# A change to a kernel

A Trainium2 kernel in raw Bass. Each change is traced through the code before it is run; then its result is given, and at the end why.

## The inputs

From the reference program:

~~~python
kernel_name = 'mk_flamingo_gated_d1_seqx_r8_6d6b5d'
~~~

The reference program's inputs, by name, type and shape:

~~~text
x: float32 [4, 256, 256]
ctx_1024: float32 [4, 256, 128]
g_xattn: float32 [1]
g_ffn: float32 [1]
L0_xattn_Wq: float32 [128, 128]
L0_xattn_bq: float32 [128]
L0_xattn_Wk: float32 [128, 128]
L0_xattn_bk: float32 [128]
L0_ffn_rw1: float32 [256, 128]
L0_ffn_rw2: float32 [128, 8]
L0_ffn_w1: float32 [8, 256, 1024]
L0_ffn_b1: float32 [8, 1024]
L0_ffn_w2: float32 [8, 1024, 256]
L0_ffn_b2: float32 [8, 256]
~~~

## The kernel

This version passes the check below. Parts that the changes do not touch are left out, as marked.

~~~python
import concourse.bass as bass
from concourse import mybir
from contextlib import ExitStack
P = 128
B, L, D = 4, 256, 256
C = 128
TOK = B * L
T = TOK // P
N_EXP, HID, TOPK = 8, 1024, 2
DC = D // P
HC = HID // P
RH = 128
EPS = 1e-5
BLOCKS = (TOPK * TOK + N_EXP + N_EXP * (P - 1)) // P
SLOTS = 1 << (BLOCKS * P - 1).bit_length()
ROWS_X = 1 + TOK + N_EXP
ZERO_TOKEN = 1 + TOK
SECOND = 2 * TOK
ROWS_Y = SECOND + TOK + 1
SKIP = 8 * TOK
# ... lines 21 to 25 left out
CAT = 2 * N_EXP + 1
PARTS_A, PARTS_B = (0, 0, 0, 1, 1, 2), (0, 1, 2, 0, 1, 0)
KCAT = len(PARTS_A) * CAT
# ... lines 29 to 35 left out
C_DUM = C_TOK + TOPK * T
# ... lines 37 to 40 left out
def flamingo_moe_kernel(nc, x, ctx_in, g_x, g_f, Wq, bq, Wk, bk, rw1, rw2, w1, b1, w2, b2, consts, out):
    F32, F16, BF16, I32 = mybir.dt.float32, mybir.dt.float16, mybir.dt.bfloat16, mybir.dt.int32
# ... lines 43 to 46 left out
    with ctx:
        def sb(name, shape, dt):
            return ctx.enter_context(nc.sbuf_tensor(name, shape, dt))
        def sem(name):
            return ctx.enter_context(nc.semaphore(name))
        x_table = nc.dram_tensor("x_table", [ROWS_X, 2 * D], F16, kind="Internal").ap()
        y_table = nc.dram_tensor("y_table", [ROWS_Y, D], F32, kind="Internal").ap()
        w_table = nc.dram_tensor("w_table", [ROWS_Y, 1], F32, kind="Internal").ap()
        w_hi = sb("w_hi", [P, QUARTERS, QW], F16)
# ... lines 56 to 63 left out
        w1f_hi = [w1f[:, u, 0, :].bitcast(F16).rearrange("p (d n) -> p d n", d=DC) for u in range(2)]
# ... lines 65 to 71 left out
        cfT = sb("cfT", [P, TOK], F32)
        qT = sb("qT", [P, TOK], F32)
        kT = sb("kT", [P, TOK], F32)
        prob = sb("prob", [P, 2, 2, L], F32)
        probT = sb("probT", [P, 2, 2, L], F32)
        lnT = sb("lnT", [P, 2, 2, L], F32)
        split = [v[:, :].bitcast(F16).rearrange("p (u j n) -> p u j n", u=2, j=2)[:, u]
                 for v in (cfT, probT[:, :, :, :].rearrange("p a b n -> p (a b n)")) for u in range(2)]
# ... lines 80 to 86 stand in the diff
            lnx_flat[:, 2 * D * b:2 * D * b + 2 * D].rearrange("p (c n) -> p c n", c=2) for b in (2, 3)]
        diag = qT[:, :].rearrange("p (b j n) -> p b j n", b=B, j=2)
        cf_flat = cf[:, :, :].rearrange("p t n -> p (t n)")
# ... lines 90 to 96 left out
        cb = sb("cb", [KCAT, D], F32)
# ... lines 98 to 111 left out
        ident16 = sb("ident16", [P, P], F16)
        identb = sb("identb", [P, P], BF16)
        upper16 = sb("upper16", [P, P], F16)
        ones16 = sb("ones16", [P, P], F16)
        iota16 = sb("iota16", [P, P], F16)
        col0 = sb("col0", [P, P], F16)
        te = [P, T, N_EXP]
        TE = T * N_EXP
        wprod = qT[:, 4 * L - 4 * TE:4 * L - 2 * TE].rearrange("p (k t e) -> p k t e", k=TOPK, t=T)
        dcat = qT[:, 4 * L - 2 * TE:4 * L].rearrange("p (k t e) -> p k t e", k=TOPK, t=T)
        elg = sb("elg", te, F32)
        top = sb("top", [P, TOPK, T], F32)
        E16 = sb("E16", [P, TOPK, T, N_EXP], F16)
        M16 = sb("M16", [P, 2 * T - 1, N_EXP], F16)
        tot = sb("tot", [P, TOPK, N_EXP], F32)
# ... lines 127 to 130 left out
        dumb = sb("dumb", [P, N_EXP], F16)
        oh = lnT[:, :, :, :].rearrange("p a b n -> p (a b n)").bitcast(F16)
        REST = BLOCKS - N_EXP
        oh_first = oh[:, 0:TOPK * TE].rearrange("p (k t e) -> p k t e", k=TOPK, t=T)
        oh_rest = lnx_flat[:, 6 * D:7 * D].bitcast(F16)[:, 0:TOPK * T * REST].rearrange("p (k n) -> p k n", n=REST)
        Etok = sb("Etok", [P, TOPK, T, N_EXP], F16)
        ltok = sb("ltok", [P, TOPK, T], F32)
        ohr = prob[:, :, :, :].rearrange("p a b n -> p (a b n)").bitcast(F16).rearrange(
            "p (k n) -> p k n", n=P)
        eb = sb("eb", [P, BLOCKS], I32)
# ... lines 141 to 148 left out
        held_v = sb("held_v", [P, 1], F32)
        warm = sb("warm", [P, 3], F32)
        z = sb("z", [P, T], F32)
        wk = sb("wk", [P, TOPK, T], F32)
        act_f = sb("act_f", [P, TOPK, N_EXP], F32)
        cat = sb("cat", [P, T, CAT], F32)
        catT = kT[:, 0:4 * P].bitcast(BF16)[0:KCAT, :]
        cb_rest, cat_rest = qT[0:KCAT, 0:D], qT[:, 0:T * CAT].rearrange("p (t e) -> p t e", t=T)
        cb_parts = [qT[0:KCAT, D + P * n:D + P * n + P].bitcast(BF16) for n in range(3)]
        cb_wide = qT[0:KCAT, D + 3 * P:D + 5 * P].bitcast(BF16)
        cb_split = cb_wide[:, 0:D]
        cat_split = lnx_flat[:, 4 * D:4 * D + T * KCAT // 2].bitcast(BF16).rearrange("p (t e) -> p t e", t=T)
        zeros = lnx_flat[:, 7 * D:8 * D]
        owner = prob[:, :, :, :].rearrange("p a b n -> p (a b n)").bitcast(F16).rearrange("p (u t n) -> p u t n", u=2, t=T)
# ... lines 163 to 165 left out
        xg = probT[:, :, :, :].rearrange("p a b n -> p (a b n)").bitcast(F16).rearrange(
            "p (u n) -> p u n", u=4)
        xT = cfT[:, 0:2 * D].bitcast(F16).rearrange("p (u n) -> p u n", u=2)
        h_hi = cf[:, :, :].rearrange("p t n -> p (t n)").bitcast(F16).rearrange(
# ... lines 170 to 172 left out
        ysb = lnx_flat[:, 0:4 * D].rearrange("p (u n) -> p u n", u=4)
        yw_hi = [ysb[:, 2 + u, 0:P].bitcast(F16) for u in range(2)]
        yw_lo = [ysb[:, 2 + u, P:D].bitcast(BF16) for u in range(2)]
        bank = [ctx.enter_context(nc.psum_tensor(f"bank{i}", [P, 512], F32)) for i in range(8)]
# ... lines 177 to 181 left out
        pick = scratch[:, at:at + TOPK * T].rearrange("p (k t) -> p k t", k=TOPK)
        slot, r_i = [scratch[:, at + n * TOPK * T:at + (n + 1) * TOPK * T].bitcast(I32) for n in (1, 2)]
        r_f = scratch[:, at + 3 * TOPK * T:at + 4 * TOPK * T]
        second = scratch[:, 4 * TE:5 * TE].rearrange("p (t e) -> p t e", t=T)
        sprod = scratch[:, 6 * TE:8 * TE].rearrange("p (k t e) -> p k t e", k=TOPK, t=T)
        aside = [bank[2 + u][:, 2 * P:4 * P] for u in range(2)]
        tile_of = [aside[1 - u][:, 0:T] for u in range(2)]
        ident = cst[:, C_ID:C_ID + P]
        desc = cst[:, C_DESC:C_DESC + N_EXP]
        lt = cst[:, C_LT:C_LT + N_EXP * (N_EXP + 1)].rearrange("p (a b) -> p a b", a=N_EXP)
        thr = cst[:, C_THR:C_THR + N_EXP]
        eend = cst[:, C_END:C_END + N_EXP]
        iota_b = cst[:, C_BLK:C_BLK + BLOCKS]
        tokp1 = cst[:, C_TOK:C_TOK + TOPK * T].rearrange("p (k t) -> p k t", k=TOPK)
        dcode = cst[:, C_DUM:C_DUM + N_EXP]
        tile_base = cst[:, C_TILE:C_TILE + T]
        in_part = [cst[0:KCAT, C_PART + n:C_PART + n + 1] for n in range(3)]
        in_cst, in_ctx, in_wqk, in_bqk, in_gate = [
            sem(n) for n in ("in_cst", "in_ctx", "in_wqk", "in_bqk", "in_gate")]
        in_x = [sem("in_x0"), sem("in_x1")]
        in_router, in_bias = sem("in_router"), sem("in_bias")
        in_w = [sem(f"in_w{r}") for r in range(RING)]
        hi_ready, lo_pool, lo_dve = sem("hi_ready"), sem("lo_pool"), sem("lo_dve")
        v_step = sem("v_step")
        small_ready, zero_ready, zero_sent = sem("small_ready"), sem("zero_ready"), sem("zero_sent")
        filler_ready = sem("filler_ready")
        var_ready, std_ready = sem("var_ready"), sem("std_ready")
        tg_ready = sem("tg_ready")
        tr_w, tr_ctx = sem("tr_w"), sem("tr_ctx")
        wT_ready, ctxT_a, ctxT_v = sem("wT_ready"), sem("ctxT_a"), sem("ctxT_v")
        q_done, k_done, q_ready, k_ready = sem("q_done"), sem("k_done"), sem("q_ready"), sem("k_ready")
        rinv_ready = sem("rinv_ready")
        energy, max_ready, exp_ready, prob_ready = sem("energy"), sem("max_ready"), sem("exp_ready"), sem("prob_ready")
        tr_ln, tr_p, probT_ready = sem("tr_ln"), sem("tr_p"), sem("probT_ready")
        lnT_v, lnT_a = sem("lnT_v"), sem("lnT_a")
        mixed, x2_ready, xn_ready = sem("mixed"), sem("x2_ready"), sem("xn_ready")
        tr_xn, xnT_ready, xnT_v, rh_done, rh_ready, logits = sem("tr_xn"), sem("xnT_ready"), sem("xnT_v"), sem("rh_done"), sem("rh_ready"), sem("logits")
        high_ready, split_ready = sem("high_ready"), sem("split_ready")
        table_sent = [sem("table_sent0"), sem("table_sent1")]
        choice_ready, counted, onehot_ready, rest_ready, codes_done, index_ready, eb_ready = [
            sem(n) for n in ("choice_ready", "counted", "onehot_ready", "rest_ready", "codes_done", "index_ready",
                             "eb_ready")]
        yidx_ready = sem("yidx_ready")
        elg_ready, hh_ready, hi_pool = sem("elg_ready"), sem("hh_ready"), sem("hi_pool")
        w1_fetched = [sem("w1_fetched0"), sem("w1_fetched1")]
        gcol_ready, ycol_ready = sem("gcol_ready"), sem("ycol_ready")
        gathered = [sem(f"gathered{s}") for s in range(4)]
        used_ready = sem("used_ready")
        scattered = [sem(f"scattered{s}") for s in range(4)]
        tr_x, xT_ready, h_done, gelu_done, h_ready, y_done, y_ready = [
            sem(n) for n in ("tr_x", "xT_ready", "h_done", "gelu_done", "h_ready", "y_done", "y_ready")]
# ... lines 233 to 238 stand in the diff
        first_scaled, first_added, both_added, all_added = [
            sem(n) for n in ("first_scaled", "first_added", "both_added", "all_added")]
        in_y = [[sem(f"in_y{k}_{q}") for q in range(T // 2)] for k in range(TOPK)]
# ... lines 242 to 257 left out
        JN = BLOCKS // 2
        LEAST = (TOPK * TOK + N_EXP + P - 1) // P
        LEAST_LAST, LEAST_ODD = (LEAST - 1) // 2, LEAST // 2
        def count(engine, col, least, most):
            return engine.value_load(used_i[0:1, col:col + 1], min_val=0, max_val=most - least) + least
        def last_pair(engine):
            return count(engine, 0, LEAST_LAST, JN - 1)
        def odd_blocks(engine):
            return count(engine, 1, LEAST_ODD, JN)
        def used_blocks(engine):
            return count(engine, 2, LEAST, BLOCKS)
        OUT_BANK = (2, 3, 6, 7)
        FOUR = 4
        NS = N_EXP
        JS = NS // 2
        def static(i):
            return isinstance(i, int) and i < NS
# ... lines 275 to 294 left out
        def _(sp):
            sp.dma_start(cst[:, :], consts).then_inc(in_cst, 16)
            sp.dma_start(cf[:, :, :], ctx_in.rearrange("b (p j) c -> p b j c", p=P)).then_inc(in_ctx, 16)
            for h in range(2):
                sp.dma_start(xs[:, 4 * h:4 * h + 4, :],
                             x[2 * h:2 * h + 2, :, :].rearrange("b (p j) n -> p b j n", p=P)).then_inc(in_x[h], 16)
            sp.dma_start(b1r, b1.rearrange("e (c p) -> (e c) p", p=P)).then_inc(in_bias, 16)
            sp.dma_start(rw1_s[:, :, :], rw1.rearrange("(d p) n -> p d n", p=P)).then_inc(in_router, 16)
            sp.dma_start(rw2_s[:, :], rw2).then_inc(in_router, 16)
            for q in range(QUARTERS):
                if q >= RING:
                    sp.wait_ge(*high_done(q - RING))
                    sp.wait_ge(*low_done(q - RING))
                if q == 16:
                    sp.wait_ge(gathered[0], 16)
# ... lines 310 to 316 left out
                sp.dma_start(dst, src).then_inc(in_w[q % RING], 16)
            sp.wait_ge(zero_ready, 2)
            for g in range(len(PARTS_B)):
                sp.dma_start(cb[CAT * g + N_EXP:CAT * g + 2 * N_EXP, :], b2).then_inc(in_cb, 16)
            def fetch_w1(j, u):
                e = sp.value_load(eb[0:1, bass.ds(2 * j + u, 1)], min_val=0, max_val=N_EXP - 1)
                if not isinstance(j, int) or j > JS:
                    sp.wait_ge(h_done, 4 * j + 2 * u - 2)
                for h in range(2):
                    sp.dma_start(w1f[:, u, h, :].bitcast(I32).unsqueeze(1),
                                 w1_words[h][:, bass.ds(e, 1), 0:QW]).then_inc(w1_fetched[u], 16)
            sp.wait_ge(eb_ready, 1)
            wait_weights(sp, QUARTERS - 3)
            fetch_w1(JS, 0)
# ... lines 331 to 339 stand in the diff
                sp.dma_start(cb[CAT * g:CAT * g + N_EXP, :],
                             y_table[ZERO_TOKEN:ZERO_TOKEN + N_EXP, :]).then_inc(in_cb, 16)
            with sp.Fori(JS + 3, JN - 1) as j:
                with sp.If(j < jl):
                    for u in range(2):
                        fetch_w1(j, u)
            for u in range(2):
                fetch_w1(jl, u)
            wait_weights(sp, QUARTERS - 1)
# ... lines 349 to 355 stand in the diff
            for q in range(T // 2):
                sp.wait_ge(out_ready, q + 1)
                sp.dma_start(out.rearrange("b (p j) n -> p b j n", p=P)[:, q, :, :],
                             y_in[:, 2 * q:2 * q + 2, :]).then_inc(out_sent, 16)
            sp.wait_ge(out_sent, 16 * (T // 2))
        @block.gpsimd
        def _(pool):
            wait = pool.wait_ge
            def lows(a, b):
                for q in range(a, b):
                    if by_dve(q):
                        continue
                    wait(*high_done(q))
# ... lines 369 to 372 left out
            def own(a, b):
                for q in range(a, b):
                    wait(in_w[q % RING], 16 * (q // RING + 1))
                    nc.gpsimd.tensor_copy(w_hi[:, q, :], stage[:, q % RING, :]).then_inc(hi_pool, 1)
                    lows(q, q + 1)
            def token_low(b):
                wait(high_ready, b + 1)
# ... lines 380 to 384 left out
            def gather(i, u):
# ... lines 386 to 388 left out
                else:
                    nc.gpsimd.tensor_copy(gcol[:, s:s + 1], gidx[:, bass.ds(i, 1)]).then_inc(gcol_ready, 1)
                    wait(gcol_ready, i - NS + 1)
                    hold(NS + 2 + u)
                    rows = gcol[:, s:s + 1]
                nc.gpsimd.indirect_dma_start(
                    out=xg[:, s, :], out_offset=None, in_=x_table,
                    in_offset=bass.IndirectOffsetOnAxis(ap=rows, axis=0)).then_inc(gathered[s], 16)
            def refill(i, u, freed, landed):
                wait(tr_x, freed + 1)
                wait(gathered[xg_slot(i, u)], landed)
                gather(i, u)
            def put(i, u):
# ... lines 402 to 404 left out
                else:
                    nc.gpsimd.tensor_copy(ycol[:, u:u + 1], yidx[:, bass.ds(i, 1)]).then_inc(ycol_ready, 1)
                    wait(ycol_ready, i - NS + 1)
                    rows = ycol[:, u:u + 1]
                wait(y_ready, i + 1)
                hold(i if static(i) else NS + u)
                nc.gpsimd.indirect_dma_start(
                    out=y_table, out_offset=bass.IndirectOffsetOnAxis(ap=rows, axis=0),
# ... lines 413 to 420 left out
            wait(index_ready, 1)
            wait(zero_sent, 32)
            for u in range(2):
                wait(table_sent[u], 32)
# ... lines 425 to 431 left out
            wait(yidx_ready, 1)
# ... lines 433 to 439 left out
            wait(index_ready, 2)
# ... lines 441 to 445 left out
            def pair(j):
                for u in range(2):
                    refill(2 * j + 2 + u, u, 2 * j + u, 16 * (j - 1))
                    put(2 * j - 2 + u, u)
            pool.wait_ge(used_ready, 1)
            jl, odd, used = last_pair(pool), odd_blocks(pool), used_blocks(pool)
            pair(JS)
            nc.gpsimd.memset(zeros, 0.0).then_inc(zeros_ready, 1)
            nc.gpsimd.memset(w_slot[:, :], 0.0).then_inc(zeros_ready, 1)
# ... lines 455 to 471 stand in the diff
                    out=w_slot[:, u:u + 1], out_offset=None, in_=w_table,
                    in_offset=bass.IndirectOffsetOnAxis(ap=last_row[:, u:u + 1], axis=0), bounds_check=ROWS_Y - 1,
                    oob_is_err=False).then_inc(in_w_slot, 16)
            pair(JS + 3)
            for u in range(2):
                nc.gpsimd.indirect_dma_start(
                    out=y_table, out_offset=bass.IndirectOffsetOnAxis(ap=last_row[:, u:u + 1], axis=0),
                    in_=zeros, in_offset=None, bounds_check=ROWS_Y - 1, oob_is_err=False).then_inc(zeros_sent, 16)
            with pool.Fori(JS + 4, JN - 1) as j:
                with pool.If(j < jl):
                    pair(j)
            put(2 * jl - 2, 0)
            with pool.If(2 * jl + 1 < used):
                put(2 * jl - 1, 1)
            for q in range(T // 2):
                wait(first_scaled, q + 1)
# ... lines 488 to 490 left out
        def _(act):
# ... lines 492 to 497 left out
                    act.wait_ge(in_w[q % RING], 16 * (q // RING + 1))
                    nc.scalar.activation(w_hi[:, q, :], stage[:, q % RING, :], ACT.Copy).then_inc(hi_ready, 1)
# ... lines 500 to 505 stand in the diff
                                 bank[2][:, :].rearrange("c (b j p) -> c b j p", b=2, j=2), ACT.Copy).then_inc(ctxT_a, 1)
            def project(h):
# ... lines 508 to 611 left out
            def gelu_half(i, u, e, half):
                act.wait_ge(h_done, 2 * i + half + 1)
                for c in range(4):
                    cc = 4 * half + c
                    bias = b1T[:, e * HC + cc:e * HC + cc + 1] if isinstance(e, int) else b1T[:, bass.ds(e * HC + cc, 1)]
                    h = bank[(0 if u == 0 else 6) + half][:, c * P:c * P + P]
                    last = nc.scalar.activation(h, h, ACT.Gelu, bias=bias)
# ... lines 619 to 625 stand in the diff
                                     ACT.Copy).then_inc(hh_ready, 1)
            at_half = (16, 17, 18, 20, 21, 22, 23, 24, 25, 27, 28, 29, 30, 31, 32, 32, 32)
            for i in range(NS):
                for half in range(2):
                    gelu_half(i, i % 2, i, half)
                    hidden_high(i, i % 2, half)
# ... lines 632 to 651 stand in the diff
                act.wait_ge(scattered[2 + u], 32)
                nc.scalar.activation(yw_hi[u], bank[4 + u][:, 0:D], ACT.Copy, scale=w_slot[:, u:u + 1]).then_inc(high_y[u], 1)
            def scale_first(q):
                act.wait_ge(in_y[0][q], 16)
                for t in (2 * q, 2 * q + 1):
                    last = nc.scalar.activation(y_in[:, t, :], y_in[:, t, :], ACT.Copy, scale=wk[:, 0, t:t + 1])
# ... lines 658 to 676 stand in the diff
            def step(ins):
                steps[0] += 1
                ins.then_inc(v_step, 1)
# ... lines 680 to 686 left out
            nc.vector.memset(zrow, 0.0).then_inc(zero_ready, 1)
# ... lines 688 to 696 left out
            nc.vector.tensor_copy(identb[:, :], ident)
# ... lines 698 to 741 left out
                    last = nc.vector.bn_aggr(mv2[:, t, :], bns2[:, t, :])
                last.then_inc(var_ready, 1)
            def second_norm(b):
# ... lines 745 to 750 stand in the diff
                    nc.vector.scalar_tensor_tensor(out=lnx[:, t, :], in0=xs[:, t, :], scalar=mv2[:, t, 0:1],
                                                   in1=inverse[:, t % 2:t % 2 + 1].broadcast_to([P, D]),
                                                   op0=ALU.subtract, op1=ALU.mult).then_inc(xn_ready, 1)
# ... lines 754 to 793 left out
            dve.wait_ge(logits, B)
            lg = bank[1][:, 0:T * N_EXP].rearrange("p (t e) -> p t e", t=T)
            for k in range(TOPK):
# ... lines 797 to 809 left out
            kte = [P, TOPK, T * N_EXP]
# ... lines 811 to 828 left out
            for k in range(0, TOPK * T, FOUR):
# ... lines 830 to 842 left out
            kb = [P, TOPK * T, REST]
            def scatter_rows(a, b, c, spare):
                nc.vector.tensor_scalar(spare, c, 0.0, float(SKIP), ALU.is_equal, ALU.mult)
                step(nc.vector.tensor_scalar(yt2[:, a:b], c, 0.0, float(SECOND), ALU.is_lt, ALU.mult))
                step(nc.vector.tensor_tensor(out=spare, in0=spare, in1=yt2[:, a:b], op=ALU.add))
                step(nc.vector.tensor_tensor(out=yidx[:, a:b], in0=spare, in1=gidx[:, a:b], op=ALU.add))
            def counts_of_choices():
                nc.vector.tensor_reduce(out=tot[:, :, :],
                                        in_=bank[5][:, 0:P].rearrange("p (k t e) -> p k e t", k=TOPK, t=T),
# ... lines 852 to 866 left out
            def rest_of_blocks(spare):
                starts = spare[:, 0:N_EXP]
                rslot, blk_i = [spare[:, TOPK * T * n:TOPK * T * (n + 1)].bitcast(I32) for n in (1, 2)]
                slotb = spare[:, TE:2 * TE].rearrange("p (t e) -> p t e", t=T)
                rprod = spare[:, 2 * TE:4 * TE].rearrange("p (k t e) -> p k t e", k=TOPK, t=T)
                same = bank[5][:, D:D + TOPK * T * REST].rearrange("p (k n) -> p k n", n=REST)
# ... lines 873 to 889 left out
            def experts_of_blocks(spare):
# ... lines 891 to 899 left out
                nc.vector.tensor_scalar(eb[:, :], found, float(N_EXP - 1), None, ALU.min).then_inc(eb_ready, 1)
            def used_counts(spare):
# ... lines 902 to 904 left out
                used = ((0, P + LEAST_LAST * 2 * P, 2 * P), (1, LEAST_ODD * 2 * P, 2 * P), (2, LEAST * P, P))
                for n, least, size in used:
# ... lines 907 to 910 left out
                for n, least, size in used:
                    last = nc.vector.tensor_scalar(used_i[:, n:n + 1], whole[:, n:n + 1], size.bit_length() - 1, None,
                                                   ALU.logical_shift_right)
                last.then_inc(used_ready, 1)
            def rest_of_indices(spare):
# ... lines 916 to 921 left out
                nc.vector.tensor_copy(held_v[:, :], spare[:, 0:1]).then_inc(index_ready, 1)
            def xT_copy(i, u):
                dve.wait_ge(tr_x, i + 1)
                if not isinstance(i, int) or i > 1:
                    dve.wait_ge(h_done, 2 * i - 2)
                nc.vector.tensor_copy(xT[:, u, :].bitcast(I32),
                                      bank[2 + u][:, 0:D].bitcast(I32)).then_inc(xT_ready, 1)
            def hidden_of(u, half):
                return bank[(0 if u == 0 else 6) + half][:, :].rearrange("p (c n) -> p c n", n=P)
            def hidden_low(i, u, half):
                cs = slice(4 * half, 4 * half + 4)
# ... lines 933 to 944 stand in the diff
                nc.vector.tensor_copy(ysb[:, y_slot(i, u), :], bank[4 + u][:, 0:D]).then_inc(y_ready, 1)
            wp2 = wprod.rearrange("p k t e -> p k (t e)")
            def weights_of_choices():
# ... lines 948 to 951 left out
                                             in1=elg[:, :, :].rearrange("p t e -> p (t e)").unsqueeze(1).broadcast_to(kte),
                                             op=ALU.mult))
                step(nc.vector.tensor_reduce(out=wk[:, :, :], in_=wprod, axis=X, op=ALU.add))
# ... lines 955 to 960 stand in the diff
                step(nc.vector.tensor_tensor(out=dcat[:, k, :, :], in0=e_bc(act_f[:, k, :]), in1=E16[:, k, :, :],
                                             op=ALU.subtract))
                step(nc.vector.tensor_tensor(out=dcat[:, k, :, :], in0=dcat[:, k, :, :], in1=t_bc(wk[:, k, :]),
                                             op=ALU.mult))
                step(nc.vector.tensor_tensor(out=wprod[:, k, :, :], in0=e_bc(act_f[:, k, :]), in1=t_bc(wk[:, k, :]),
                                             op=ALU.mult))
            def constant_sum():
# ... lines 968 to 970 left out
                nc.vector.tensor_tensor(out=cat[:, :, N_EXP:2 * N_EXP], in0=wprod[:, 0, :, :], in1=wprod[:, 1, :, :],
                                        op=ALU.add).then_inc(cat_ready, 1)
            def cat_parts():
                dve.wait_ge(cat_ready, 1)
                part = [cat_split[:, :, CAT * g:CAT * (g + 1)] for g in range(len(PARTS_A))]
# ... lines 976 to 978 left out
                nc.vector.tensor_tensor(out=part[5], in0=cat_rest, in1=part[3], op=ALU.subtract).then_inc(cat_split_ready, 1)
                nc.vector.tensor_copy(part[1], part[0]).then_inc(cat_split_ready, 1)
                nc.vector.tensor_copy(part[2], part[0]).then_inc(cat_split_ready, 1)
                nc.vector.tensor_copy(part[4], part[3]).then_inc(cat_split_ready, 1)
            def constant_parts():
# ... lines 984 to 988 left out
            def constant_choice():
# ... lines 990 to 995 left out
            def owners(u, b):
                step(nc.vector.tensor_copy(last_token[:, u:u + 1], gidx[:, bass.ds(b, 1)]))
                step(nc.vector.tensor_scalar(tile_of[u], tile_base, last_token[:, u:u + 1], 0.5, ALU.add, ALU.mult))
                for t in range(0, T, FOUR):
                    nc.vector.tensor_tensor(out=owner[:, u, t:t + FOUR, :], in0=iota16[:, :].unsqueeze(1).broadcast_to(kf),
                                            in1=tile_of[u][:, t:t + FOUR].unsqueeze(2).broadcast_to(kf),
                                            op=ALU.is_equal).then_inc(owner_ready, 1)
# ... lines 1003 to 1012 left out
            hidden_low(0, 0, 0)
            ahead = {0: (15,), 1: (18,), 2: (19,), 3: (22,), 4: (25,), 5: (26,), 6: (30,)}
            behind = {0: (17,), 2: (21,), 3: (24,), 5: (28, 29), 6: (31,)}
            for i in range(NS - 1):
# ... lines 1017 to 1019 left out
                hidden_low(i, u, 1)
                xT_copy(i + 2, u)
                if i == 1:
                    rest_of_starts(aside[u])
                elif i == 2:
                    rest_of_blocks(aside[u])
                elif i == 3:
                    rest_of_indices(aside[u])
                elif i == 4:
                    experts_of_blocks(aside[u])
                    used_counts(aside[u])
                for q in behind.get(i, ()):
                    low(q)
                hidden_low(i + 1, 1 - u, 0)
# ... lines 1034 to 1060 stand in the diff
            def low_of_y(u):
                dve.wait_ge(high_y[u], 1)
                nc.vector.scalar_tensor_tensor(out=yw_lo[u], in0=bank[4 + u][:, 0:D], scalar=w_slot[:, u:u + 1], in1=yw_hi[u],
                                               op0=ALU.mult, op1=ALU.subtract).then_inc(low_y[u], 1)
            def add_second(q):
                dve.wait_ge(first_added, q + 1)
                dve.wait_ge(in_y[1][q], 16)
                for t in (2 * q, 2 * q + 1):
# ... lines 1069 to 1099 stand in the diff
            e_bank = [1, 2, 0, 7]
            def keep_busy(n, b, data):
                for _ in range(n):
# ... lines 1103 to 1107 left out
            for a in range(2):
                last = tr(bank[0][:, C * a:C * a + C], wqk[:, a, :], ident)
            last.then_inc(tr_w, 1)
            pe.wait_ge(in_ctx, 16)
            for h in range(2):
                for t in range(4):
                    last = tr(bank[1 + h][:, P * t:P * t + P], cf[:, 4 * h + t, :], ident)
# ... lines 1115 to 1130 left out
            def lnT_tr(b):
# ... lines 1132 to 1139 left out
                for c in range(2):
                    for j in range(2):
                        last = tr(o[:, L * c + P * j:L * c + P * j + P], xs[:, 2 * b + j, P * c:P * c + P], ident)
# ... lines 1143 to 1161 left out
            def xnT_tr(b):
                pe.wait_ge(xn_ready, 2 * b + 2)
                for c in range(2):
                    for j in range(2):
                        last = tr(bank[e_bank[b]][:, L * c + P * j:L * c + P * j + P], lnx[:, 2 * b + j, P * c:P * c + P], ident)
# ... lines 1167 to 1219 left out
            tr(bank[7][:, 0:HC * N_EXP], b1r, cst[0:HC * N_EXP, C_ID:C_ID + HC * N_EXP]).then_inc(tr_w, 1)
# ... lines 1221 to 1237 left out
            for kt in range(TOPK * T):
# ... lines 1239 to 1241 left out
                last = mm(bank[0][:, 0:N_EXP], ohr[:, kt, :], oh_first[:, kt // T, kt % T, :], start=False,
                          stop=(kt == TOPK * T - 1))
            last.then_inc(codes_done, 1)
            keep_busy(14, 1, filler)
            def rest_of_codes():
                pe.wait_ge(rest_ready, 1)
                for kt in range(TOPK * T):
                    last = mm(bank[4][:, D:D + REST], ohr[:, kt, :], oh_rest[:, kt, :], start=(kt == 0),
                              stop=(kt == TOPK * T - 1))
                last.then_inc(codes_done, 1)
            def tokens_tr(i, u):
                s = xg_slot(i, u)
                pe.wait_ge(*tokens_in(i, u))
                for c in range(2 * DC):
                    if c < DC:
                        last = tr(bank[2 + u][:, :].bitcast(F16)[:, P * c:P * c + P], xg[:, s, P * c:P * c + P], ident16[:, :])
                    else:
                        last = tr(bank[2 + u][:, :].bitcast(BF16)[:, P * c:P * c + P],
                                  xg[:, s, P * c:P * c + P].bitcast(BF16), identb[:, :])
                last.then_inc(tr_x, 1)
            experts = [pe.alloc_register(f"expert_{n}") for n in ("before", "even")]
            def load_experts(j):
                for k, r in enumerate(experts):
                    pe.load(r, eb[0:1, bass.ds(2 * j - 1 + k, 1)])
            def up(i, u, e, c):
                if c == 0:
                    pe.wait_ge(xT_ready, i + 1)
                    if e is None:
                        pe.wait_ge(w1_fetched[u], 16 * (i - u) - 32 * (JS - 1))
# ... lines 1271 to 1284 left out
            def down(i, u, e, c):
# ... lines 1286 to 1288 left out
                ex = e if isinstance(e, int) else bass.ds(e, 1)
                mm(o, h_hi[:, u, c, :], w2_hi[:, ex, 1, c, :], start=(c == 0), stop=False)
                mm(o, h_hi[:, u, c, :], w2_lo[:, ex, 1, c, :], start=False, stop=False)
                last = mm(o, h_lo[:, u, c, :], w2_hi[:, ex, 1, c, :], start=False, stop=(c == HC - 1))
                if c == HC - 1:
                    last.then_inc(y_done, 1)
# ... lines 1295 to 1301 left out
            for i in range(NS):
                u = i % 2
                wait_weights(pe, QPE * i + 1)
                for half in range(2):
# ... lines 1306 to 1316 left out
                    if i == NS - 1 and half == 0:
                        pe.wait_ge(eb_ready, 1)
                        pe.reg_mov(experts[0], NS - 1)
                        pe.load(experts[1], eb[0:1, 2 * JS:2 * JS + 1])
# ... lines 1321 to 1333 stand in the diff
                eb_ = first_half(j)
                load_experts(j + 1)
                for half in range(2):
                    ups(i + 1, 1, None, half)
                    if half == 0:
                        tokens_tr(i + 2, 0)
                    downs(i, 0, eb_, half)
            wait_weights(pe, QUARTERS - 1)
# ... lines 1342 to 1353 stand in the diff
                mm(bank[OUT_BANK[q]][:, D:2 * D], catT[:, P * t + P:P * t + 2 * P], cb_split, start=False, stop=False)
            def owned_by(u, final):
                pe.wait_ge(high_y[u], 1)
# ... lines 1357 to 1368 left out
            with pe.If(2 * jl + 1 < used):
                for half in range(2):
                    ups(2 * jl + 1, 1, None, half)
                    downs(2 * jl, 0, eb_, half)
                el = pe.value_load(eb[0:1, bass.ds(2 * jl + 1, 1)], min_val=0, max_val=N_EXP - 1)
# ... lines 1374 to 1381 left out
            with pe.Else():
                first_constants()
                for c in range(HC):
                    down(2 * jl, 0, eb_, c)
# ... lines 1386 to 1392 left out
def shape_constants():
    import numpy as np
    c = np.zeros((P, C_ALL), np.float32)
# ... lines 1396 to 1401 left out
    lt = np.zeros((N_EXP, N_EXP + 1), np.float32)
# ... lines 1403 to 1409 left out
    c[:, C_TOK:C_TOK + TOPK * T] = np.concatenate([token, -token], axis=1)
# ... lines 1411 to 1416 left out
def kernel(**inputs):
# ... lines 1418 to 1430 left out
    args.append(nc.dram_tensor("out_0", (B, L, D), _mybir.dt.float32, kind="ExternalOutput").ap())
# ... lines 1432 to 1434 left out
~~~

## The check

Each version is built for the chip and then run in the instruction-level simulator with its race detector on. The run must end, and the outputs must be finite and agree with the reference within bounds. A version can fail by a data race, a semaphore race, a deadlock, NaN or inf, wrong values, a read of memory that it has not written, or a refusal by the build. The simulator fills memory that was never written with NaN and refuses most reads of bytes that still belong to an earlier tile.

## Change 1, to the kernel above

~~~diff
--- before.py
+++ after.py
@@ -80,7 +80,8 @@
         xnT = kT[:, :].rearrange("p (u c n) -> p u c n", u=2, c=2)
         rh = qT[:, 0:3 * L].rearrange("p (u n) -> p u n", u=3)
         lnx_flat = lnx[:, :, :].rearrange("p t n -> p (t n)")
-        zrow = lnx_flat[0:N_EXP, 0:D].bitcast(F16)
+        zrow32 = lnx_flat[0:N_EXP, 0:D]
+        zrow = zrow32.bitcast(F16)
         wqk = lnx_flat[:, 2 * D:2 * D + 2 * C].rearrange("p (a n) -> p a n", a=2)
         wqkT = lnx_flat[:, 3 * D:3 * D + 2 * C].rearrange("p (a n) -> p a n", a=2)
         xT_of = [lnT[:, 0, :, :], lnT[:, 1, :, :]] + [
@@ -233,6 +234,7 @@
         tr_cat, catT_ready, cat_ready, cat_split_ready, cb_ready, in_cb, out_ready, out_sent = [
             sem(n) for n in ("tr_cat", "catT_ready", "cat_ready", "cat_split_ready", "cb_ready", "in_cb", "out_ready",
                              "out_sent")]
+        wk_ready = sem("wk_ready")
         weights_sent, row_ready, zeros_ready, zeros_sent, in_w_slot, owner_ready = [
             sem(n) for n in ("weights_sent", "row_ready", "zeros_ready", "zeros_sent", "in_w_slot", "owner_ready")]
         high_y, low_y = [[sem(f"{n}_y{u}") for u in range(2)] for n in ("high", "low")]
@@ -331,9 +333,15 @@
             fetch_w1(JS, 1)
             sp.wait_ge(used_ready, 1)
             jl, odd = last_pair(sp), odd_blocks(sp)
-            for j in (JS + 1, JS + 2):
-                for u in range(2):
-                    fetch_w1(j, u)
+            for u in range(2):
+                fetch_w1(JS + 1, u)
+            sp.wait_ge(wk_ready, 1)
+            for k in range(TOPK):
+                sp.dma_start(w_table[1 + k * SECOND:1 + k * SECOND + TOK, :].rearrange(
+                    "(b p j) o -> p b (j o)", b=B, j=2), wk[:, k, :].rearrange("p (b j) -> p b j", b=B)).then_inc(
+                        weights_sent, 16)
+            for u in range(2):
+                fetch_w1(JS + 2, u)
             for i in range(JS, NS):
                 sp.wait_ge(*scattered_by(i, i % 2))
             for g in range(len(PARTS_B)):
@@ -349,7 +357,7 @@
             sp.wait_ge(zeros_sent, 32)
             sp.wait_ge(scattered[0], 16 * jl - 32)
             sp.wait_ge(scattered[1], 16 * odd - 48)
-            for k, q in ((0, 0), (0, 1), (1, 0), (0, 2), (1, 1), (0, 3), (1, 2), (1, 3)):
+            for k, q in [(k, q) for k in range(TOPK) for q in range(T // 2)]:
                 r0 = 1 + k * SECOND + 2 * q * P
                 sp.dma_start((y_in, y_in2)[k][:, 2 * q:2 * q + 2, :],
                              y_table[r0:r0 + 2 * P, :].rearrange("(p t) n -> p t n", p=P)).then_inc(in_y[k][q], 16)
@@ -455,17 +463,9 @@
             for u, b in ((0, 2 * jl), (1, 2 * odd - 1)):
                 nc.gpsimd.tensor_copy(last_row[:, u:u + 1], yidx[:, bass.ds(b, 1)]).then_inc(row_ready, 1)
             pair(JS + 1)
-            wait(zeros_ready, 2)
-            nc.gpsimd.dma_start(w_table[0:1, :], zeros[0:1, 0:1]).then_inc(weights_sent, 16)
-            nc.gpsimd.dma_start(w_table[1 + TOK:1 + SECOND, :].rearrange("(p j) o -> p (j o)", p=P),
-                                zeros[:, 0:TOK // P]).then_inc(weights_sent, 16)
-            wait(cat_ready, 1)
-            for k in range(TOPK):
-                nc.gpsimd.dma_start(w_table[1 + k * SECOND:1 + k * SECOND + TOK, :].rearrange(
-                    "(b p j) o -> p b (j o)", b=B, j=2), wk[:, k, :].rearrange("p (b j) -> p b j", b=B)).then_inc(
-                        weights_sent, 16)
             pair(JS + 2)
             wait(weights_sent, 64)
+            wait(zeros_ready, 2)
             wait(row_ready, 2)
             for u in range(2):
                 nc.gpsimd.indirect_dma_start(
@@ -500,6 +500,9 @@
             act.wait_ge(zero_ready, 1)
             act.dma_start(x_table[0:1, :], zrow[0:1, :]).then_inc(zero_sent, 16)
             act.dma_start(x_table[ZERO_TOKEN:ROWS_X, :], zrow).then_inc(zero_sent, 16)
+            act.dma_start(w_table[0:1, :], zrow32[0:1, 0:1]).then_inc(weights_sent, 16)
+            act.dma_start(w_table[1 + TOK:1 + SECOND, :].rearrange("(p j) o -> p (j o)", p=N_EXP),
+                          zrow32[:, 0:TOK // N_EXP]).then_inc(weights_sent, 16)
             nc.scalar.activation(warm[:, 0:1], eps[:, :], ACT.Sqrt)
             act.wait_ge(tr_ctx, 2)
             nc.scalar.activation(cfT[:, 512:1024].rearrange("c (b p j) -> c b j p", b=2, j=2),
@@ -619,7 +622,7 @@
                 last.then_inc(gelu_done, 1)
             def hidden_high(i, u, half):
                 act.wait_ge(gelu_done, 2 * i + half + 1)
-                if half == 0 and i > 1:
+                if half == 0 and (not isinstance(i, int) or i > 1):
                     act.wait_ge(y_done, i - 1)
                 nc.scalar.activation(h_hi[:, u, 4 * half:4 * half + 4, :],
                                      bank[(0 if u == 0 else 6) + half][:, :].rearrange("p (c n) -> p c n", n=P),
@@ -632,20 +635,23 @@
                     high(at_half[2 * i + half], at_half[2 * i + half + 1])
             act.wait_ge(used_ready, 1)
             jl, used = last_pair(act), used_blocks(act)
-            def gelus(i, u):
-                e = act.value_load(eb[0:1, bass.ds(i, 1)], min_val=0, max_val=N_EXP - 1)
-                for half in range(2):
-                    gelu_half(i, u, e, half)
-            with act.Fori(JS, JN - 1) as j:
-                with act.If(j < jl):
-                    for u in range(2):
-                        gelus(2 * j + u, u)
-            gelus(2 * jl, 0)
             def catT_copies():
                 act.wait_ge(tr_cat, 1)
                 for h in range(2):
                     nc.scalar.activation(catT[:, 4 * P * h:4 * P * (h + 1)], aside[h].bitcast(BF16)[0:KCAT, :],
                                          ACT.Copy).then_inc(catT_ready, 1)
+            def gelus(i, u, aside_of_half=None):
+                e = act.value_load(eb[0:1, bass.ds(i, 1)], min_val=0, max_val=N_EXP - 1)
+                for half in range(2):
+                    gelu_half(i, u, e, half)
+                    hidden_high(i, u, half)
+                    if half == 0 and aside_of_half:
+                        aside_of_half()
+            with act.Fori(JS, JN - 1) as j:
+                with act.If(j < jl):
+                    for u in range(2):
+                        gelus(2 * j + u, u)
+            gelus(2 * jl, 0, catT_copies)
             def high_of_y(i, u):
                 act.wait_ge(y_done, i + 1)
                 act.wait_ge(in_w_slot, 32)
@@ -658,19 +664,16 @@
                 last.then_inc(first_scaled, 1)
             with act.If(2 * jl + 1 < used):
                 gelus(2 * jl + 1, 1)
-                catT_copies()
                 high_of_y(2 * jl, 0)
                 scale_first(0)
                 high_of_y(2 * jl + 1, 1)
-                scale_first(1)
+                for q in range(1, T // 2):
+                    scale_first(q)
             with act.Else():
-                catT_copies()
                 high_of_y(2 * jl - 1, 1)
-                scale_first(0)
-                scale_first(1)
+                for q in range(T // 2):
+                    scale_first(q)
                 high_of_y(2 * jl, 0)
-            for q in range(2, T // 2):
-                scale_first(q)
         @block.vector
         def _(dve):
             steps = [0]
@@ -745,6 +748,7 @@
                 dve.wait_ge(std_ready, SECOND_DEV[b])
                 if b == 0:
                     dve.wait_ge(zero_sent, 32)
+                    dve.wait_ge(weights_sent, 32)
                 inverse = bank[3 + b][:, 0:2]
                 step(nc.vector.reciprocal(inverse, rstd2[:, 2 * b:2 * b + 2]))
                 for t in (2 * b, 2 * b + 1):
@@ -933,12 +937,6 @@
                 dve.wait_ge(hh_ready, 2 * i + half + 1)
                 nc.vector.tensor_tensor(out=h_lo[:, u, cs, :], in0=hidden_of(u, half), in1=h_hi[:, u, cs, :],
                                         op=ALU.subtract).then_inc(h_ready, 1)
-            def hidden_split(i, u, half):
-                if half == 0:
-                    dve.wait_ge(y_done, i - 1)
-                dve.wait_ge(gelu_done, 2 * i + half + 1)
-                nc.vector.tensor_copy(h_hi[:, u, 4 * half:4 * half + 4, :], hidden_of(u, half)).then_inc(hh_ready, 1)
-                hidden_low(i, u, half)
             def y_copy(i, u):
                 dve.wait_ge(y_done, i + 1)
                 slot_free(dve, i, u)
@@ -955,6 +953,7 @@
                 step(nc.vector.scalar_tensor_tensor(out=wk[:, :, :], in0=wk[:, :, :], scalar=tg[:, 1:2],
                                                     in1=z[:, :].unsqueeze(1).broadcast_to([P, TOPK, T]),
                                                     op0=ALU.mult, op1=ALU.mult))
+                nc.vector.memset(held_v[:, :], 0.0).then_inc(wk_ready, 1)
             def constant_weights(k):
                 if k == 0:
                     step(nc.vector.tensor_scalar(act_f[:, :, :], tot[:, :, :], 0.0, None, ALU.is_gt))
@@ -1034,27 +1033,32 @@
                 y_copy(i, u)
             def pair(j, between=(), behind=()):
                 i = 2 * j
-                if isinstance(j, int) and j == JS:
-                    hidden_low(i - 1, 1, 1)
-                else:
-                    hidden_split(i - 1, 1, 1)
+                hidden_low(i - 1, 1, 1)
                 xT_copy(i + 1, 1)
-                hidden_split(i, 0, 0)
+                hidden_low(i, 0, 0)
                 y_copy(i - 1, 1)
                 for work in between:
                     work()
-                hidden_split(i, 0, 1)
+                hidden_low(i, 0, 1)
                 xT_copy(i + 2, 0)
-                hidden_split(i + 1, 1, 0)
+                hidden_low(i + 1, 1, 0)
                 y_copy(i, 0)
                 for work in behind:
                     work()
-            pair(JS, behind=(weights_of_choices,))
-            dve.wait_ge(used_ready, 1)
-            jl, odd, used = last_pair(dve), odd_blocks(dve), used_blocks(dve)
-            pair(JS + 1, (lambda: constant_weights(0), lambda: constant_weights(1)), (constant_sum, cat_parts))
-            pair(JS + 2, (lambda: owners(0, 2 * jl),), (lambda: owners(1, 2 * odd - 1),))
-            pair(JS + 3, (constant_parts,), (constant_choice,))
+            loaded = {}
+            def load_last_pair():
+                dve.wait_ge(used_ready, 1)
+                loaded["last_pair"] = last_pair(dve)
+            def load_odd_blocks():
+                loaded["odd_blocks"] = odd_blocks(dve)
+            def load_used_blocks():
+                loaded["used_blocks"] = used_blocks(dve)
+            pair(JS, (weights_of_choices,), (load_last_pair,))
+            pair(JS + 1, (lambda: constant_weights(0), lambda: constant_weights(1)), (constant_sum, load_odd_blocks))
+            jl, odd = loaded["last_pair"], loaded["odd_blocks"]
+            pair(JS + 2, (cat_parts,), (lambda: owners(0, 2 * jl), load_used_blocks))
+            used = loaded["used_blocks"]
+            pair(JS + 3, (lambda: owners(1, 2 * odd - 1),), (constant_parts, constant_choice))
             with dve.Fori(JS + 4, JN - 1) as j:
                 with dve.If(j < jl):
                     pair(j)
@@ -1069,31 +1073,34 @@
                     last = nc.vector.scalar_tensor_tensor(out=y_in[:, t, :], in0=y_in2[:, t, :], scalar=wk[:, 1, t:t + 1],
                                                           in1=y_in[:, t, :], op0=ALU.mult, op1=ALU.add)
                 last.then_inc(both_added, 1)
-            hidden_split(2 * jl - 1, 1, 1)
+            hidden_low(2 * jl - 1, 1, 1)
             xT_copy(2 * jl + 1, 1)
-            hidden_split(2 * jl, 0, 0)
-            with dve.If(2 * jl + 1 < used):
-                y_copy(2 * jl - 1, 1)
-                hidden_split(2 * jl, 0, 1)
-                hidden_split(2 * jl + 1, 1, 0)
-                low_of_y(0)
-                hidden_split(2 * jl + 1, 1, 1)
-                add_second(0)
-                low_of_y(1)
-                add_second(1)
-            with dve.Else():
-                hidden_split(2 * jl, 0, 1)
-                low_of_y(1)
-                add_second(0)
-                add_second(1)
-                low_of_y(0)
-            for q in range(2, T // 2):
-                add_second(q)
-            for q in range(T // 2):
+            hidden_low(2 * jl, 0, 0)
+            def add_last(q):
                 dve.wait_ge(both_added, q + 1)
                 dve.wait_ge(all_added, q + 1)
                 nc.vector.tensor_tensor(out=y_in[:, 2 * q:2 * q + 2, :], in0=bank[OUT_BANK[q]][:, :].rearrange(
                     "p (t n) -> p t n", t=2), in1=y_in[:, 2 * q:2 * q + 2, :], op=ALU.add).then_inc(out_ready, 1)
+            with dve.If(2 * jl + 1 < used):
+                y_copy(2 * jl - 1, 1)
+                hidden_low(2 * jl, 0, 1)
+                hidden_low(2 * jl + 1, 1, 0)
+                low_of_y(0)
+                hidden_low(2 * jl + 1, 1, 1)
+                low_of_y(1)
+                add_second(0)
+                add_second(1)
+            with dve.Else():
+                hidden_low(2 * jl, 0, 1)
+                low_of_y(1)
+                add_second(0)
+                low_of_y(0)
+                add_second(1)
+            add_second(2)
+            add_last(0)
+            add_second(3)
+            for q in range(1, T // 2):
+                add_last(q)
         @block.tensor
         def _(pe):
             mm, tr = nc.tensor.matmul, nc.tensor.transpose
@@ -1321,13 +1328,15 @@
                         pe.wait_ge(used_ready, 1)
                         jl = last_pair(pe)
                         used = used_blocks(pe)
-            def first_half(j):
+            def first_half(j, between=None):
                 ea, eb_ = [pe.snap(r, min_val=0, max_val=N_EXP - 1) for r in experts]
                 for half in range(2):
                     ups(2 * j, 0, None, half)
                     if half == 0:
                         tokens_tr(2 * j + 1, 1)
                     downs(2 * j - 1, 1, ea, half)
+                    if half == 0 and between:
+                        between()
                 return eb_
             def pair(j):
                 i = 2 * j
@@ -1342,12 +1351,14 @@
             with pe.Fori(JS, JN - 1) as j:
                 with pe.If(j < jl):
                     pair(j)
-            eb_ = first_half(jl)
-            pe.wait_ge(cat_split_ready, 4)
-            pe.wait_ge(xT_ready, 2 * jl + 2)
-            for t in range(T):
-                last = tr(aside[t // 4].bitcast(BF16)[0:KCAT, P * (t % 4):P * (t % 4) + P], cat_split[:, t, :], identb[:, :])
-            last.then_inc(tr_cat, 1)
+            def cat_tr():
+                pe.wait_ge(cat_split_ready, 4)
+                pe.wait_ge(xT_ready, 2 * jl + 2)
+                for t in range(T):
+                    last = tr(aside[t // 4].bitcast(BF16)[0:KCAT, P * (t % 4):P * (t % 4) + P], cat_split[:, t, :],
+                              identb[:, :])
+                last.then_inc(tr_cat, 1)
+            eb_ = first_half(jl, cat_tr)
             def constants_of(q):
                 t = 2 * q
                 mm(bank[OUT_BANK[q]][:, :], catT[:, P * t:P * t + P], cb_wide, start=True, stop=False)
~~~

### Trace

1. Hunks in order.
 - `zrow32` is an F32 view of `lnx_flat[0:8, 0:256]`; `zrow` is its F16 view.
 - A new semaphore `wk_ready`.
 - SP: the two `wk` to `w_table` DMAs move here between `fetch_w1(5,·)` and `fetch_w1(6,·)`. The order of the `y_in`/`y_in2` loads changes.
 - Pool: loses its four `w_table` DMAs and `wait(cat_ready, 1)`; `wait(zeros_ready, 2)` moves down.
 - ACT: two zero DMAs to `w_table`. `hidden_high` takes register indices, `gelus` calls it, and `catT_copies` runs between the halves of block 2jl. `scale_first` is reordered.
 - DVE: `weights_sent, 32` wait before `lnx` is rewritten; `hidden_split` is gone; `memset(held_v)` raises `wk_ready`. Register loads are deferred, `cat_parts`, `owners(0)`, `owners(1)` and `constant_parts` move among slots of `pair`, and `add_last` is interleaved.
 - PE: `cat_tr` runs between the halves of `first_half(jl)`.

2. Constants: BLOCKS = 24, JN = 12, LEAST = 17, LEAST_LAST = 8, NS = 8, JS = 4, ROWS_Y = 3073. So jl lies in 8..11, and DVE pairs 4, 5, 6, 7 are always run unrolled.

3. Is `w_table` fully written? ACT writes row 0 and rows 1025..2048 as [8,128], from `zrow32[:, 0:128]`. SP writes rows 1..1024 and 2049..3072. That is 3073 rows. The zero source is written by `nc.vector.memset(zrow, 0.0).then_inc(zero_ready, 1)` over all 512 F16 elements, and zero bits are zero in F32 too. ACT has `act.wait_ge(zero_ready, 1)`. Closed.

4. Can `weights_sent` be met by the wrong increments? Total is 64: 32 from ACT, 32 from SP. DVE waits for 32 in `second_norm(0)`; SP's two follow `sp.wait_ge(wk_ready, 1)`, raised much later in DVE order, so only ACT's can meet 32. Pool's 64 is the whole total. The Trainium skill's DMA page says only the full count means landed, and both waits ask for a full count of what can be outstanding.

5. Is `wk` complete at `wk_ready`? The write is inside `step(...)`, which increments `v_step`; the rest of `step` is left out. The memset follows on DVE. The printed `wk` lines do not rewrite it later. `held_v` was last written in `rest_of_indices` at i = 3, earlier on the same queue. No fault shown.

6. Dynamic blocks on ACT. For i = 8: `h_done` 17, gelu into bank 0, `gelu_done` 17, `y_done` 7 (block 6 has left `h_hi[:,0]`), copy, `hh_ready` 17. DVE `hidden_low(8,0,0)` waits `hh_ready` 17, so its `h_lo` write inherits the `y_done` wait through ACT. For i = 15 half 1: `hh_ready` 32 and DVE asks for 32. PE finishes `downs(i-2)` in program order before `ups(i)`, so `y_done >= i-1` never waits on ACT's own later work. No cycle.

7. `cat_tr` at the last pair, with jl = 8: PE runs `ups(16, half 0)`, `tokens_tr(17,1)` giving `tr_x` 18, `downs(15, half 0)`, then waits `xT_ready` 18. DVE reaches `xT_copy(17,1)` after `hidden_low(15,1,1)`, needing `hh_ready` 32 (ACT's last dynamic pair) and `h_done` 32 (from `ups(15, half 1)`, already issued). `cat_split_ready` comes from pair 6. ACT waits `tr_cat` only after half 0 of block 16. No deadlock, and both banks 2 and 3 have been copied out before the transposes.

8. DVE scratch in PSUM. `aside[u]` is `bank[2+u][:, 256:512]`, and `tile_of = [aside[1 - u][:, 0:T] ...]`. So `tile_of[0]` is bank 3 columns 256:264 and `tile_of[1]` is bank 2 columns 256:264. `tokens_tr(i, u)` writes bank 2+u, columns 0:256 in F32 terms. Is each bank quiet at the slot where `owners` now runs?

9. First the old slots. `between` follows `xT_copy(i + 1, 1)`, which empties bank 3. The next bank 3 write is `tokens_tr(2j+3, 1)`, after `ups(2j+2, ..., 0)`, whose `pe.wait_ge(xT_ready, i + 1)` asks for 2j+3. DVE gives that by `xT_copy(i + 2, 0)`, after `between`. So `between` owns bank 3, and `owners(0)` there was ordered. Likewise `behind` owns bank 2: `tokens_tr(2j+4, 0)` needs `xT_ready` 2j+4, from the next pair's `xT_copy(·, 1)`. `owners(1)` fitted.

10. New slot of `owners(0)`: `behind` of pair 6, i = 12. DVE order is `hidden_low(12,0,1)`, `xT_copy(14,0)` (raising `xT_ready` to 15), `hidden_low(13,1,0)`, `y_copy(12,0)`, then `owners(0, 2*jl)` with its write and reads in bank 3. PE, after raising `y_done` to 13, goes to pair 7: `ups(14, 0, None, 0)` asks `xT_ready` 15, already met, then `tokens_tr(15, 1)` writes bank 3. Its printed wait is `tokens_in(15,1)`, the gather.

11. Might the gather or another wait order it? Pool issues the gather of 15 in its `pair(6)` on `tr_x` 14 and the slot's earlier gather; neither depends on `owners`. `ups(14)` needs the hidden bank of block 12, released by `hidden_low(12,·)`, before `owners`. `downs` of block 13 reads h values partly from pair 7's `hidden_low(13,1,1)`, but that half comes after `tokens_tr(15,1)` in `first_half`; half 0 also comes after it. `owner_ready` is raised for the final owner matmuls. Part of `up`, lines 1271 to 1284, is left out, yet a printed DVE increment after `owners(0)` begins that PE could need is only `owner_ready` or pair 7's, and pair 7's `xT_copy(15,1)` itself waits for `tr_x` 16, the end of these very transposes.

12. Timing supports overlap. After `y_done` 13, PE has one half of `ups` (a short run of matmuls) before the transposes. DVE has `y_copy`, two small steps and two 512-element compares that read `tile_of[0]`. The PSUM page says bank × quadrant is the unit: disjoint columns of one bank still collide for a TensorE write and a VectorE read.

13. `owners(1)` in `between` of pair 7, i = 14: bank 2. `xT_copy(15,1)` has raised `xT_ready` to 16, which lets PE through `ups(15, half 0)` to `tokens_tr(16, 0)` in bank 2. The same fault, mirrored.

14. Remaining places. `cat_parts` in pair 6 still follows `constant_sum` and precedes `constant_parts`, which reuses `qT[0:KCAT, 0:D]`. The `jl`, `odd` and `used` loads precede their uses. `add_last(0)` waits `both_added` 1 and `all_added` 1. The `y_in` reorder keeps per-slot semaphores `in_y[k][q]`. No cycle shows.

15. Weighing: values, coverage of `w_table` and the ACT split all hold. The two `owners` calls swapped slots while `tile_of` kept `aside[1 - u]`, so each works in the bank PE is free to refill. The columns are disjoint, so values in a functional run would stay right; what fails is the unordered access of PE and DVE to banks 3 and 2. Forecast: a PSUM bank conflict, first at block 15's transposes.

Verdict before the run: it fails with a data race (chance of passing: 14 in 100).

### Result

The version failed with a data race.

~~~text
PsumBankConflict: PSUM bank conflict (core 0): DVE WRITE(bank3) and the earlier PE WRITE(bank3) both use PSUM bank 3, partitions 0-31, and nothing orders them: the earlier instruction is PE instruction #1274 and engine DVE is only synchronized with PE instructions through #1246.
Prior Instruction I-3404 :  PE Matmult out=[dt.bfloat16@bank3_set+384:[[1024, 128], [1, 128]]] in=[dt.bfloat16@identb_set:[[128, 128], [1, 128]], dt.bfloat16@probT_set+896:[[2048, 128], [1, 128]]] start_tensor_calc=True stop_tensor_calc=True is_transpose=True tile_size=(128, 128) tile_position=(0, 0)  update:S[tr_x]++1
Current Instruction I-2163 : DVE TensorScalarPtr wait:S[v_step]>=74 out=[dt.float32@bank3_set+256:[[512, 128], [1, 8]]] in=[dt.float32@cst_set+528:[[539, 128], [1, 8]], dt.float32@last_token_set:[[2, 128], [1, 1]], 0.5] op0=AluOpType.add reverse0=False op1=AluOpType.mult reverse1=False apply_transpose=False is_tensor_scalar_addr=False is_scalar_tensor_tensor=False is_tensor_tensor_scan=False negate_second_output=False  update:S[v_step]++1
~~~

## Trying a fix

Steps 10, 13 and 15 found it: DVE `I-2163` reads `last_token` column 0, so it is the `tile_of[0]` write of `owners(0)`; PE #1274 is block 15's last transpose into bank 3. `owners(1)` has the mirrored fault. `tile_of` must follow the swapped slots.

~~~diff
--- before.py
+++ after.py
@@ -187,5 +187,5 @@
         sprod = scratch[:, 6 * TE:8 * TE].rearrange("p (k t e) -> p k t e", k=TOPK, t=T)
         aside = [bank[2 + u][:, 2 * P:4 * P] for u in range(2)]
-        tile_of = [aside[1 - u][:, 0:T] for u in range(2)]
+        tile_of = [aside[u][:, 0:T] for u in range(2)]
         ident = cst[:, C_ID:C_ID + P]
         desc = cst[:, C_DESC:C_DESC + N_EXP]
~~~

`owners(0)` now works in bank 2, whose next write, `tokens_tr(16, 0)`, needs `xT_ready` 16 from the later `xT_copy(15, 1)`. `owners(1)` works in bank 3, refilled only after `xT_copy(16, 0)`. Shapes, columns and counts stay. The risk is a left-out use of `tile_of`, or a fault hidden in the moved `constant_parts` or `cat_parts`; a pass is more likely. Chance of passing: 87 in 100.

The patched version passed the check.

The pass confirms that the one-line patch removes the reported conflict, and no further fault showed; the patched version was not run on a chip. It cures the fault: both `owners` calls keep their new slots, and no wait or overlap is given up. The mirrored case in bank 2 was never reported by itself, so its mending is not proven alone. "Must follow" is too strong: returning both calls to their old slots would also mend it, but takes back part of the change.

## Why change 1 failed

The rule is in the message and on the Trainium skill's PSUM page: two engines must not meet in one bank and quadrant, even at disjoint columns. Before the change, `owners(0)` ran in `between`, where bank 3 had just been emptied and its refill waited for `xT_copy(i + 2, 0)`. A chip would raise `PSUM_COLLISION`, with the DVE write mostly dropped, if the accesses overlap in time.

The trace in hindsight. The forecast was right, by the right cause. Step 10 decided it: `xT_ready` 15 is already met, so `tokens_tr(15, 1)` is free while `owners(0)` works in bank 3.

Step 11 rested on unseen lines of `up` and `tokens_in`; the message settles that nothing there orders the pair.

To carry over. When work that borrows a PSUM bank as scratch moves to another slot of a two-bank pipeline, recheck which bank the other engine may refill in that slot, and count the whole bank in every quadrant that both engines touch, not the columns.
